# A change to a kernel

A Trainium2 kernel in raw Bass. Each change is traced through the code before it is run; then its result is given, and at the end why.

## The inputs

From the reference program:

~~~python
kernel_name = 'mk_vit_tower_d2_tok_img1024_r4_d17c4e'
~~~

The reference program's inputs, by name, type and shape:

~~~text
x: float32 [16, 3, 96, 96]
L0_tok_W: float32 [256, 768]
L0_tok_b: float32 [256]
L0_tok_cls_token: float32 [1, 1, 256]
L0_tok_pos_embed: float32 [1, 37, 256]
L0_attn_W_kv: float32 [256, 64]
L0_attn_g_kv: float32 [64]
L0_attn_W_kdec: float32 [64, 256]
L0_attn_W_vdec: float32 [64, 256]
L0_attn_W_q: float32 [256, 128]
L0_attn_W_qdec: float32 [128, 256]
L0_attn_W_krope: float32 [256, 512]
L0_attn_W_qrope: float32 [128, 512]
L0_attn_W_o: float32 [256, 256]
L0_ffn_shared_up: float32 [1, 256, 1024]
L0_ffn_shared_down: float32 [1, 1024, 256]
L0_ffn_routed_up: float32 [8, 256, 1024]
L0_ffn_routed_down: float32 [8, 1024, 256]
L0_ffn_router_w: float32 [256, 8]
L1_attn_w_in: float32 [256, 256]
L1_attn_w_x: float32 [256, 96]
L1_attn_w_dt: float32 [64, 256]
L1_attn_b_dt: float32 [256]
L1_attn_A_log: float32 [256, 16]
L1_attn_Dp: float32 [256]
L1_ffn_gate_weight: float32 [64, 256]
L1_ffn_e_bias: float32 [64]
L1_ffn_w1: float32 [64, 128, 256]
L1_ffn_w2: float32 [64, 256, 128]
L1_ffn_w3: float32 [64, 128, 256]
L1_ffn_shared_gate: float32 [256, 256]
L1_ffn_shared_up: float32 [256, 256]
L1_ffn_shared_down: float32 [256, 256]
~~~

## The kernel

This version passes the check below. Parts that the changes do not touch are left out, as marked.

~~~python
from contextlib import ExitStack
import numpy as np
import concourse.bass as bass
from concourse import mybir
F32 = mybir.dt.float32
BF16 = mybir.dt.bfloat16
ALU = mybir.AluOpType
ACT = mybir.ActivationFunctionType
AX = mybir.AxisListType
P = 128
B = 16
T = 37
NT = B * T
NTILE = -(-NT // P)
ROWS = [min(P, NT - P * t) for t in range(NTILE)]
NPAD = NTILE * P
HALF = NT // 2
D = 256
KP = 768 // P
LN_EPS = 1e-5
RMS_EPS = 1e-6
NH, HD, RD = 16, 16, 32
R_KV, R_Q = 64, 128
SCALE = float(HD + RD) ** -0.5
IMGS = 3
GR = IMGS * T
GROUPS = [(g * GR, min(GR, NT - g * GR)) for g in range(-(-NT // GR))]
NG = len(GROUPS)
MASKED = -1e30
SCR_ROPE = 16 * NT + NG * NH * 32 + 4 * NT + 2 * NT + 4 * P
E0, F0 = 9, 1024
FT0 = F0 // P
K0 = 2
SLOTS0 = 2
SHARED = SLOTS0
TS = 2 * P
ITEMS0 = (K0 * NT + (E0 - 1) * (TS - 1)) // TS
CHUNKS = -(-NT // TS)
NS = 16
R_DT = 64
DT_MIN, DT_MAX = 0.001, 0.1
E1, F1 = 66, 128
NR1, NGRP, TOPG, TOPK = 64, 8, 4, 8
CAP = 256
SCALE1 = 2.5
SLOTS1 = 3
NI = 72
W1C = 2 * 2 * F1 + D
REMOVED = -3e38
def vit_tower(nc, A, out):
    ctx = ExitStack()
    with ctx:
        def sb(name, shape, dt=F32):
            return ctx.enter_context(nc.sbuf_tensor(name, shape, dt))
        def sem(name):
            return ctx.enter_context(nc.semaphore(name))
        PS = ctx.enter_context(nc.psum_tensor("PS", [P, 8, 512], F32))
# ... lines 58 to 70 left out
        before = sb("before", [P, 8, 8])
# ... lines 72 to 82 left out
        b_dt = sb("b_dt", [P, 2])
# ... lines 84 to 88 left out
        SCR = 22800
        scratch = sb("scratch", [P, SCR])
        def views(*shapes):
            at, out_ = 0, []
            for rows, shape in shapes:
                n = int(np.prod(shape))
                v = scratch[0:rows, at:at + n]
                if len(shape) > 1:
                    names = "abcd"[:len(shape)]
                    v = v.rearrange(f"p ({' '.join(names)}) -> p {' '.join(names)}",
                                    **{c: s for c, s in zip(names[1:], shape[1:])})
                out_.append(v)
                at += n
            assert at <= SCR, at
            return out_
# ... lines 104 to 127 left out
        by_expert = nc.dram_tensor("by_expert", (ITEMS0 + SLOTS0, 2, P, D), F32, kind="Internal").ap()
# ... lines 129 to 148 left out
        BA = 4
        (u, dt, dtu, spa, spb, bT, cT, dtl, inpT, rest, barA, hs, hc, du) = views(
            (P, (2, NT)), (P, (2, NT)), (P, (2, NT)), (P, (2, NT)), (P, (2, NT)),
            (NS, (NT,)), (NS, (NT,)), (R_DT, (NT,)), (NS, (NT,)), (NS, (2, NT)),
            (P, (BA, NT)), (P, (2, NT)), (P, (4, NT)), (P, (2, NT)))
        inp3 = sb("inp3", [96, NT], BF16)
        c3 = sb("c3", [96, NT], BF16)
        mid_b = sb("mid_b", [NS, NT], BF16)
# ... lines 157 to 187 left out
        dve_step = sem("dve_step")
# ... lines 189 to 218 left out
        u_mm, u_ready, dtl_mm, dtl_ready = sem("u_mm"), sem("u_ready"), sem("dtl_mm"), sem("dtl_ready")
        b_mm, b_ready, c_mm, c_ready = sem("b_mm"), sem("b_ready"), sem("c_mm"), sem("c_ready")
        dt_mm, sp_abs, sp_ln, sp_max = sem("dt_mm"), sem("sp_abs"), sem("sp_ln"), sem("sp_max")
        dt_ready, dtu_ready, a_exp, a_ready = sem("dt_ready"), sem("dtu_ready"), sem("a_exp"), sem("a_ready")
        c3_ready, inp3_ready = sem("c3_ready"), sem("inp3_ready")
        g_mm, inp_ready, ring_ready, du_ready = sem("g_mm"), sem("inp_ready"), sem("ring_ready"), sem("du_ready")
        barA_ready, ib_mm, cb_mm, scanned = sem("barA_ready"), sem("ib_mm"), sem("cb_mm"), sem("scanned")
        hc_ready, hc_used, yscan_mm = sem("hc_ready"), sem("hc_used"), sem("yscan_mm")
        r1_mm, sig_ready, chosen_ready, pos_mm = sem("r1_mm"), sem("sig_ready"), sem("chosen_ready"), sem("pos_mm")
        w1_in = [sem(f"w1_in{s}") for s in range(SLOTS1)]
        count_mm, active_ready, place_mm, onehot_ready, lists_mm, lists_ready = (
            sem(n) for n in ("count_mm", "active_ready", "place_mm", "onehot_ready", "lists_mm", "lists_ready"))
        gu_mm, silu_ready, hT_ready = sem("gu_mm"), sem("silu_ready"), sem("hT_ready")
        y1_mm, y1_taken, out_done = sem("y1_mm"), sem("y1_taken"), sem("out_done")
        block = ctx.enter_context(nc.Block())
        YG = [(0, 1), (2, 3), (4,)]
        def spread_keys(copy, g, j):
            c0, rows = GROUPS[g]
            r = slice(32 * j, 32 * j + 32)
            return copy(keys[g % 2][r, :, j, 0:rows], qk[r, 1, :, :, c0:c0 + rows].rearrange("p m a n -> p (m a) n"))
        @block.sync
        def _(sp):
            for k in range(KP):
                sp.dma_start(patches[:, k, :], A["patchesT"][k]).then_inc(patch_in[k], 16)
                sp.dma_start(wtok[:, k, :], A["W_tok"][k]).then_inc(patch_in[k], 16)
            sp.dma_start(rowsel, A["rowsel"]).then_inc(pos_in, 16)
            sp.dma_start(posb, A["posb"]).then_inc(pos_in, 16)
            sp.dma_start(ident[:, :], A["ident"]).then_inc(ident_in, 16)
            for dst, name in ((wkv[:, :, :], "wkv"), (wq[:, :, :], "wq"), (g_kv[:, :], "g_kv"),
                              (ones64[:, :], "ones64"), (wkac, "wkac"), (cosT[:, :], "cosT"),
                              (sinT[:, :], "sinT"), (wvdec[:, :], "wvdec"), (wo[:, :, :], "wo"),
                              (maskb[:, :, :], "maskb"), (identb[:, :], "identb")):
                sp.dma_start(dst, A[name]).then_inc(attn_in, 16)
            sp.wait_ge(embed_mm, NTILE)
            for dst, name in ((wqa, "wqa"), (wqb, "wqb"), (wkar, "wkar"), (wkbr, "wkbr")):
                sp.dma_start(dst, A[name]).then_inc(attn2_in, 16)
            for dst, name in ((rw0[:, :, :], "rw0"), (gw1[:, :, :], "gw1"), (e_bias[:, :], "e_bias"),
                              (before[:, :, :], "before"), (onesb[:, :], "onesb"), (upperb[:, :], "upperb"),
                              (validb[:, :], "validb"), (upto[:, :], "upto"), (place[:, :], "place"),
                              (numbers[:, :], "numbers")):
                sp.dma_start(dst, A[name]).then_inc(route_in, 16)
            for dst, name in ((w_in[:, :, :], "w_in"), (w_x[:, :, :], "w_x"), (w_dt[:, :], "w_dt"),
                              (b_dt[:, :], "b_dt"), (a_log[:, :, :], "a_log"), (d_p[:, :], "d_p"),
                              (sel[:, :, :], "sel")):
                sp.dma_start(dst, A[name]).then_inc(scan_in, 16)
            sp.dma_start(w0dn[:, SHARED], A["w0dn"][0]).then_inc(dn_in[SHARED], 16)
            sp.wait_ge(rope_mm, 8)
            sp.dma_start(w0up[:, SHARED], A["w0up"][0]).then_inc(up_in[SHARED], 16)
            for s in range(2):
                sp.dma_start(w1s[:, s, :], A["w1"][NR1 + s]).then_inc(w1_in[s], 16)
            sp.wait_ge(items_ready, 1)
            iters0 = sp.value_load(items[0:1, ITEMS0 + SLOTS0:ITEMS0 + SLOTS0 + 1], min_val=2, max_val=ITEMS0 // SLOTS0)
            for s in range(SLOTS0):
                e = sp.value_load(items[0:1, s:s + 1], min_val=1, max_val=E0 - 1)
                sp.dma_start(w0up[:, s], A["w0up"][e]).then_inc(up_in[s], 16)
                sp.dma_start(w0dn[:, s], A["w0dn"][e]).then_inc(dn_in[s], 16)
            with sp.Fori(0, iters0 - 1) as i:
                for s in range(SLOTS0):
                    e = sp.value_load(items[0:1, bass.ds(i * SLOTS0 + (SLOTS0 + s), 1)], min_val=1, max_val=E0 - 1)
                    sp.wait_ge(up_mm, i * (SLOTS0 * 4) + (FT0 + (s + 1) * 4))
                    sp.dma_start(w0up[:, s], A["w0up"][e]).then_inc(up_in[s], 16)
                    sp.wait_ge(y_mm, i * SLOTS0 + (3 + s + 1))
                    sp.dma_start(w0dn[:, s], A["w0dn"][e]).then_inc(dn_in[s], 16)
            sp.wait_ge(lists_ready, 1)
            iters = sp.value_load(lists[0:1, 2 * NI:2 * NI + 1], min_val=2, max_val=-(-NR1 // SLOTS1))
            for s in range(SLOTS1):
                if s < 2:
                    sp.wait_ge(y1_mm, 3 * (s + 1))
                e = sp.value_load(lists[0:1, s:s + 1], min_val=0, max_val=NR1 - 1)
                sp.dma_start(w1s[:, s, :], A["w1"][e]).then_inc(w1_in[s], 16)
            with sp.Fori(0, iters - 1) as i:
                for s in range(SLOTS1):
                    e = sp.value_load(lists[0:1, bass.ds(i * SLOTS1 + (SLOTS1 + s), 1)], min_val=0, max_val=NR1 - 1)
                    sp.wait_ge(y1_mm, i * (SLOTS1 * 3) + (6 + (s + 1) * 3))
                    sp.dma_start(w1s[:, s, :], A["w1"][e]).then_inc(w1_in[s], 16)
            for t in range(NTILE):
                sp.wait_ge(y1_taken, iters * (3 * SLOTS1) + (6 + t // 2 + 1))
                sp.dma_start(out[t * P:t * P + ROWS[t], :], h[0:ROWS[t], t, :]).then_inc(out_done, 16)
            sp.wait_ge(out_done, 16 * NTILE)
        @block.gpsimd
        def _(pool):
            nc.gpsimd.memset(vpad[:, :, :, HD:32], 0.0).then_inc(v_ones, 1)
            nc.gpsimd.memset(zeros[:, :], 0.0).then_inc(zeros_ready, 1)
            pool.wait_ge(embed_mm, NTILE)
            nc.gpsimd.memset(keys[0], 0.0)
            for idx in range(8):
                which, m = idx // 4, idx % 4
                pool.wait_ge(rope_read, idx + 1)
                r = rt[:, idx % 2]
                nc.gpsimd.tensor_tensor(qk[:, which, m, 0, :], r[:, 0, :], r[:, 1, :], ALU.subtract)
                nc.gpsimd.tensor_tensor(qk[:, which, m, 1, :], r[:, 2, :], r[:, 3, :], ALU.add).then_inc(rope_done, 1)
            pool.wait_ge(rope_mm, 8)
            pool.wait_ge(kvn_ready, 1)
            nc.gpsimd.memset(keys[1], 0.0).then_inc(keys_zero, 1)
            pool.wait_ge(keys_zero, 1)
            pool.wait_ge(zeros_ready, 1)
            rows_by_expert = by_expert.rearrange("i j p d -> (i j p) d")
            part = (ITEMS0 + SLOTS0) * TS // SLOTS0
# ... lines 317 to 319 left out
            for u in range(2 * NG):
                rows = GROUPS[u // 2][1]
                x = u % 2
                pool.wait_ge(sums_ready, u + 1)
                nc.gpsimd.tensor_tensor(prob[0:rows, u % 3, :, 0:rows], prob[0:rows, u % 3, :, 0:rows],
                                        rsum[0:rows, 8 * x:8 * x + 8].unsqueeze(2).broadcast_to([rows, 8, rows]),
                                        ALU.mult).then_inc(p_ready, 1)
            pool.wait_ge(items_ready, 1)
            iters0 = pool.value_load(items[0:1, ITEMS0 + SLOTS0:ITEMS0 + SLOTS0 + 1], min_val=2, max_val=ITEMS0 // SLOTS0)
            for s in range(SLOTS0):
                pool.wait_ge(y_out[s], 16)
            pool.wait_ge(slots_ready, 1)
            for t in range(NTILE):
                for k in range(K0):
                    nc.gpsimd.indirect_dma_start(
                        rows_by_expert, bass.IndirectOffsetOnAxis(ap=slots[0:ROWS[t], k, t:t + 1], axis=0),
                        xn[0:ROWS[t], t, :], None).then_inc(sorted_out, 16)
            pool.wait_ge(sorted_out, 16 * NTILE * K0)
            for s in range(SLOTS0):
                pool.dma_start(xe[:, s, :].rearrange("p (j d) -> p j d", j=2),
                               by_expert[s].rearrange("j p d -> p j d")).then_inc(xe_in[s], 16)
            with pool.Fori(0, iters0) as i:
                for s in range(SLOTS0):
                    pool.wait_ge(xeT_mm, i * SLOTS0 + (s + 1))
                    pool.dma_start(xe[:, s, :].rearrange("p (j d) -> p j d", j=2),
                                   by_expert[i * SLOTS0 + (SLOTS0 + s)].rearrange("j p d -> p j d")).then_inc(xe_in[s], 16)
                    pool.wait_ge(y_taken, i * SLOTS0 + (6 + s + 1))
                    pool.dma_start(by_expert[i * SLOTS0 + s].rearrange("j p d -> p j d"),
                                   ysb[:, s, :].rearrange("p (j d) -> p j d", j=2)).then_inc(y_out[s], 16)
            for s in range(SLOTS0):
                pool.wait_ge(xe_in[s], iters0 * 16 + 16)
            for s in range(SLOTS0):
                pool.wait_ge(y_out[s], iters0 * 16 + 16)
            pool.sem_inc(y_all_out, 1)
            pool.wait_ge(y_all_out, 1)
            for t in range(NTILE):
                for k in range(K0):
                    nc.gpsimd.indirect_dma_start(
                        yg[0:ROWS[t], k, t, :], None, rows_by_expert,
                        bass.IndirectOffsetOnAxis(ap=slots[0:ROWS[t], k, t:t + 1], axis=0)).then_inc(yg_in[t], 16)
        @block.scalar
        def _(act):
            steps = [0]
            def link(ins):
                steps[0] += 1
                ins.then_inc(act_step, 1)
                act.wait_ge(act_step, steps[0])
            def layernorm(l):
                act.wait_ge(var_ready, l + 1)
                nc.scalar.activation(std[:, :], mv[:, :, 1], ACT.Sqrt, bias=LN_EPS).then_inc(std_ready, 1)
                act.wait_ge(xT_mm, l + 1)
                nc.scalar.copy(xT[:, 1, :], PS[:, 2:4, :].rearrange("p b n -> p (b n)")[:, 0:NPAD]).then_inc(xT_hi, 1)
            layernorm(0)
            act.wait_ge(qc_mm, 1)
            nc.scalar.copy(qc.rearrange("p (b n) -> p b n", b=2), PS[:, 2:4, 0:HALF]).then_inc(qc_ready, 1)
            act.wait_ge(kv_ready, 1)
            nc.scalar.activation(sq, kv_sb, ACT.Square).then_inc(sq_ready, 1)
            act.wait_ge(ms_mm, 1)
            nc.scalar.activation(rms.rearrange("p (b n) -> p b n", b=2), PS[0:R_KV, 4:6, 0:HALF], ACT.Sqrt,
                                 bias=RMS_EPS).then_inc(rms_ready, 1)
            act.wait_ge(v_ones, 1)
            for i in range(NG // 2):
# ... lines 382 to 392 left out
            def keys_of(g):
                if g >= 2:
                    act.wait_ge(s_mm, 2 * g - 2)
                spread_keys(nc.scalar.copy, g, 0)
                spread_keys(nc.scalar.copy, g, 1).then_inc(keys_act, 1)
            def exps(u):
                rows = GROUPS[u // 2][1]
                p = prob[0:rows, u % 3, :, 0:rows]
                act.wait_ge(s_shift, u + 1)
                nc.scalar.activation(p, p, ACT.Exp, scale=SCALE).then_inc(exp_ready, 1)
                if u % 2 and u // 2 + 2 < NG:
                    keys_of(u // 2 + 2)
# ... lines 405 to 429 left out
            act.wait_ge(r0_shift, 1)
            nc.scalar.activation(lg0[:, :, :], lg0[:, :, :], ACT.Exp).then_inc(r0_exp, 1)
            for f in range(FT0):
                z = f % 2
# ... lines 434 to 445 left out
            act.wait_ge(scan_in, 7 * 16)
            nc.scalar.activation(a_neg[:, :, :], a_log[:, :, :], ACT.Exp).then_inc(a_exp, 1)
            act.wait_ge(u_mm, 1)
            for c in range(2):
                last = nc.scalar.copy(u[:, c, :].rearrange("p (b n) -> p b n", b=2), PS[:, 2 * c:2 * c + 2, 0:HALF])
            last.then_inc(u_ready, 1)
            act.wait_ge(dtl_mm, 1)
            nc.scalar.copy(dtl.rearrange("p (b n) -> p b n", b=2), PS[0:R_DT, 4:6, 0:HALF]).then_inc(dtl_ready, 1)
            act.wait_ge(b_mm, 1)
            nc.scalar.copy(bT.rearrange("p (b n) -> p b n", b=2), PS[0:NS, 6:8, 0:HALF]).then_inc(b_ready, 1)
            act.wait_ge(c_mm, 1)
            nc.scalar.copy(cT.rearrange("p (b n) -> p b n", b=2), PS[0:NS, 4:6, 0:HALF]).then_inc(c_ready, 1)
            act.wait_ge(sp_max, 1)
            link(nc.scalar.activation(spa, spb, ACT.Abs))
            link(nc.scalar.activation(spa, spa, ACT.Exp, scale=-1.0))
            nc.scalar.activation(spa, spa, ACT.Ln, bias=1.0).then_inc(sp_ln, 1)
            act.wait_ge(dt_ready, 1)
            act.wait_ge(a_ready, 1)
            act.wait_ge(ring_ready, 1)
            for n in range(NS):
                for c in range(2):
                    k = 2 * n + c
                    if k >= BA:
                        act.wait_ge(scanned, k - BA + 1)
                    nc.scalar.activation(barA[:, k % BA, :].rearrange("p (b t) -> p b t", b=B)[:, :, 1:T],
                                         dt[:, c, :].rearrange("p (b t) -> p b t", b=B)[:, :, 1:T], ACT.Exp,
                                         scale=a_neg[:, c, n:n + 1]).then_inc(barA_ready, 1)
            layernorm(3)
            act.wait_ge(r1_mm, 1)
            nc.scalar.activation(scores[:, :, :].rearrange("p t e -> p (t e)"), PS[:, 7, 0:NTILE * NR1],
                                 ACT.Sigmoid).then_inc(sig_ready, 1)
            def silu_of(x):
                for n in range(2):
                    act.wait_ge(gu_mm, x * 2 + (n + 1))
                    nc.scalar.activation(silu_g[:, n, :], PS[:, 2 * n, 0:HALF], ACT.Silu).then_inc(silu_ready, 1)
# ... lines 481 to 488 left out
        def _(dve):
            steps = [0]
            def step(ins):
                steps[0] += 1
                ins.then_inc(dve_step, 1)
            def settle():
                dve.wait_ge(dve_step, steps[0])
            def link(ins):
                step(ins)
                settle()
            def layernorm(l):
                for t in range(NTILE):
                    step(nc.vector.bn_stats(stats[:, t, :], h[:, t, :]))
                settle()
                for t in range(NTILE):
                    last = nc.vector.bn_aggr(mv[:, t, :], stats[:, t, :])
                last.then_inc(var_ready, 1)
                dve.wait_ge(std_ready, l + 1)
                link(nc.vector.reciprocal(rstd[:, :], std[:, :]))
                for t in range(NTILE):
                    nc.vector.tensor_scalar(xn[:, t, :], h[:, t, :], mv[:, t, 0:1], rstd[:, t:t + 1],
                                            ALU.subtract, ALU.mult).then_inc(xn_ready, 1)
                dve.wait_ge(xT_mm, l + 1)
                nc.vector.tensor_copy(xT[:, 0, :], PS[:, 0:2, :].rearrange("p b n -> p (b n)")[:, 0:NPAD]).then_inc(xT_lo, 1)
            def rank_of(score):
                sj = score.unsqueeze(2).broadcast_to([P, NTILE, 8, 8])
                se = score.unsqueeze(3).broadcast_to([P, NTILE, 8, 8])
                step(nc.vector.tensor_tensor(cmp_gt[:, :, :, :], sj, se, ALU.is_gt))
                link(nc.vector.tensor_tensor(cmp_eq[:, :, :, :], sj, se, ALU.is_equal))
                link(nc.vector.tensor_tensor(cmp_eq[:, :, :, :].rearrange("p t e j -> p t (e j)"),
                                             cmp_eq[:, :, :, :].rearrange("p t e j -> p t (e j)"),
                                             before[:, :, :].rearrange("p e j -> p (e j)").unsqueeze(1).broadcast_to([P, NTILE, 64]),
                                             ALU.mult))
                link(nc.vector.tensor_tensor(cmp_gt[:, :, :, :], cmp_gt[:, :, :, :], cmp_eq[:, :, :, :], ALU.add))
                link(nc.vector.tensor_reduce(rank[:, :, :], cmp_gt[:, :, :, :], AX.X, ALU.add))
# ... lines 524 to 540 left out
            def table(tab):
                return tab[:, :].unsqueeze(1).broadcast_to([P, 8, T])
# ... lines 543 to 553 left out
            def keys_of(g):
                if g >= 2:
                    dve.wait_ge(s_mm, 2 * g - 2)
                spread_keys(nc.vector.tensor_copy, g, 2)
                spread_keys(nc.vector.tensor_copy, g, 3).then_inc(keys_dve, 1)
# ... lines 559 to 562 left out
            def shift_scores(u):
# ... lines 564 to 566 left out
                S = PS[0:rows, 2 * x:2 * x + 2, 0:4 * GR].rearrange("p j (m n) -> p j m n", m=4)[:, :, :, 0:rows]
# ... lines 568 to 575 left out
            def sums(u):
                rows = GROUPS[u // 2][1]
                rs = rsum[0:rows, 8 * (u % 2):8 * (u % 2) + 8]
                dve.wait_ge(exp_ready, u + 1)
                if u >= 2:
                    dve.wait_ge(p_ready, u - 1)
                link(nc.vector.tensor_reduce(rs, prob[0:rows, u % 3, :, 0:rows], AX.X, ALU.add))
                nc.vector.reciprocal(rs, rs).then_inc(sums_ready, 1)
# ... lines 584 to 595 left out
            def over_e(v, n=8):
                return v[:, :].unsqueeze(2).broadcast_to([P, NTILE, n])
# ... lines 598 to 669 left out
            dve.wait_ge(a_exp, 1)
            nc.vector.tensor_scalar(a_neg[:, :, :], a_neg[:, :, :], -1.0, None, ALU.mult).then_inc(a_ready, 1)
            nc.vector.memset(barA.rearrange("p r (b t) -> p r b t", b=B)[:, :, :, 0:1], 0.0).then_inc(ring_ready, 1)
            def split3(parts, x):
                link(nc.vector.tensor_copy(parts[0:NS, :], x))
                link(nc.vector.tensor_tensor(rest[:, 0, :], x, parts[0:NS, :], ALU.subtract))
                link(nc.vector.tensor_copy(parts[32:32 + NS, :], rest[:, 0, :]))
                link(nc.vector.tensor_copy(mid_b[:, :], rest[:, 0, :]))
                link(nc.vector.tensor_tensor(rest[:, 1, :], rest[:, 0, :], mid_b[:, :], ALU.subtract))
                return nc.vector.tensor_copy(parts[64:64 + NS, :], rest[:, 1, :])
            dve.wait_ge(c_ready, 1)
            split3(c3, cT).then_inc(c3_ready, 1)
            dve.wait_ge(dt_mm, 1)
            for c in range(2):
                for n, bank in enumerate((2 * c, 2 * c + 1)):
                    last = nc.vector.tensor_scalar(spb[:, c, n * HALF:(n + 1) * HALF], PS[:, bank, 0:HALF],
                                                   b_dt[:, c:c + 1], None, ALU.add)
            last.then_inc(sp_max, 1)
            dve.wait_ge(sp_max, 1)
            dve.wait_ge(sp_ln, 1)
            link(nc.vector.tensor_scalar(spb, spb, 0.0, None, ALU.max))
            link(nc.vector.tensor_tensor(spa, spa, spb, ALU.add))
            nc.vector.tensor_scalar(dt, spa, DT_MAX - DT_MIN, DT_MIN, ALU.mult, ALU.add).then_inc(dt_ready, 1)
            dve.wait_ge(dt_ready, 1)
            dve.wait_ge(u_ready, 1)
            nc.vector.tensor_tensor(dtu, dt, u, ALU.mult).then_inc(dtu_ready, 1)
            for c in range(2):
                last = nc.vector.tensor_scalar(du[:, c, :], u[:, c, :], d_p[:, c:c + 1], None, ALU.mult)
            last.then_inc(du_ready, 1)
            dve.wait_ge(g_mm, 1)
            dve.wait_ge(b_ready, 1)
            nc.vector.tensor_tensor(inpT.rearrange("p (b n) -> p b n", b=2), PS[0:NS, 6:8, 0:HALF],
                                    bT.rearrange("p (b n) -> p b n", b=2), ALU.mult).then_inc(inp_ready, 1)
            dve.wait_ge(inp_ready, 1)
            split3(inp3, inpT).then_inc(inp3_ready, 1)
            IB = PS[:, 3:5, :].rearrange("p b n -> p (b n)")[:, 0:NT]
            CB = PS[:, 5:7, :].rearrange("p b n -> p (b n)")[:, 0:NT]
            for n in range(NS):
                dve.wait_ge(ib_mm, n + 1)
                for c in range(2):
                    k = 2 * n + c
                    dve.wait_ge(barA_ready, k + 1)
                    if k >= 2:
                        dve.wait_ge(hc_ready, k - 1)
                    nc.vector.tensor_tensor_scan(hs[:, c, :], barA[:, k % BA, :], IB, 0.0, ALU.mult, ALU.add).then_inc(scanned, 1)
                dve.wait_ge(cb_mm, n + 1)
                for c in range(2):
                    k = 2 * n + c
                    dve.wait_ge(scanned, k + 1)
                    if k >= 4:
                        dve.wait_ge(hc_used, k - 3)
                    nc.vector.tensor_tensor(hc[:, k % 4, :], hs[:, c, :], CB, ALU.mult).then_inc(hc_ready, 1)
            dve.wait_ge(yscan_mm, 1)
            for t in range(NTILE):
                step(nc.vector.tensor_tensor(h[0:ROWS[t], t, :], PS[0:ROWS[t], t // 2, (t % 2) * D:(t % 2 + 1) * D],
                                             h[0:ROWS[t], t, :], ALU.add))
            settle()
            layernorm(3)
            def hidden(x):
                for n in range(2):
                    dve.wait_ge(silu_ready, x * 2 + (n + 1))
                    nc.vector.tensor_tensor(hT1[:, n * HALF:(n + 1) * HALF], silu_g[:, n, :], PS[:, 2 * n + 1, 0:HALF],
                                            ALU.mult).then_inc(hT_ready, 1)
            def add_output(x, gate):
                for grp, tiles in enumerate(YG):
                    dve.wait_ge(y1_mm, x * 3 + (grp + 1))
                    dve.wait_ge(y1_taken, x * 3 + (grp + 1))
                    for t in tiles:
                        y = PS[0:ROWS[t], 4 + grp, (t % 2) * D:(t % 2 + 1) * D]
                        if gate is None:
                            last = nc.vector.tensor_tensor(h[0:ROWS[t], t, :], y, h[0:ROWS[t], t, :], ALU.add)
                        else:
                            last = nc.vector.scalar_tensor_tensor(h[0:ROWS[t], t, :], y, gate(t), h[0:ROWS[t], t, :],
                                                                  ALU.mult, ALU.add)
                    last.then_inc(y1_taken, 1)
# ... lines 745 to 750 left out
            for t in range(NTILE):
                for g in range(NGRP):
                    step(nc.vector.max(top8g[:, t * NGRP + g, :], sfc[:, t, 8 * g:8 * g + 8]))
            hidden(0)
            settle()
            link(nc.vector.tensor_tensor(gscore[:, :, :].rearrange("p t g -> p (t g)"), top8g[:, :, 0], top8g[:, :, 1], ALU.add))
            rank_of(gscore[:, :, :])
            link(nc.vector.tensor_scalar(gscore[:, :, :], rank[:, :, :], float(TOPG), None, ALU.is_lt))
            link(nc.vector.tensor_tensor(tmp[:, :, :].rearrange("p t (g e) -> p (t g) e", g=NGRP),
                                         sfc[:, :, :].rearrange("p t (g e) -> p (t g) e", g=NGRP),
                                         gscore[:, :, :].rearrange("p t g -> p (t g)").unsqueeze(2).broadcast_to([P, NTILE * NGRP, 8]),
# ... lines 762 to 773 left out
            step(nc.vector.tensor_scalar(active[:, :], PS[0:NR1, 6, 256:257], 0.0, None, ALU.is_gt))
            nc.vector.tensor_scalar(activeb[:, :], PS[0:NR1, 6, 256:257], 0.0, None, ALU.is_gt).then_inc(active_ready, 1)
            dve.wait_ge(place_mm, 1)
            link(nc.vector.tensor_copy(upto_n[:, :], PS[0:NR1, 6, 256:257]))
            nc.vector.tensor_scalar(onehot[:, :], place[:, :], upto_n[:, 0:1], active[:, 0:1], ALU.is_equal,
                                    ALU.mult).then_inc(onehot_ready, 1)
            link(nc.vector.tensor_tensor(scores[:, :, :], scores[:, :, :], chosen[:, :, :], ALU.mult))
            link(nc.vector.tensor_reduce(r5[:, :], scores[:, :, :], AX.X, ALU.add))
# ... lines 782 to 804 left out
        def _(pe):
            mm = nc.tensor.matmul
            def transpose_xn(l):
                if l == 0:
                    pe.wait_ge(ident_in, 16)
                for t in range(NTILE):
                    pe.wait_ge(xn_ready, NTILE * l + t + 1)
                    for c in range(2):
                        last = nc.tensor.transpose(PS[:, 2 * c + t // 4, (t % 4) * P:(t % 4 + 1) * P],
                                                   xn[:, t, c * P:(c + 1) * P], ident[:, :])
                last.then_inc(xT_mm, 1)
                pe.wait_ge(xT_lo, l + 1)
                pe.wait_ge(xT_hi, l + 1)
            def half(n):
                return slice(n * HALF, (n + 1) * HALF)
# ... lines 820 to 840 left out
            pe.wait_ge(qc_ready, 1)
            pe.wait_ge(attn2_in, 4 * 16)
            for idx in range(8):
                which, m, b0 = idx // 4, idx % 4, 4 * (idx % 2)
                if idx == 1:
                    pe.wait_ge(rms_ready, 1)
                if idx >= 2:
                    pe.wait_ge(rope_read, idx - 1)
                if idx == 4:
                    pe.wait_ge(kvn_ready, 1)
                for n in range(2):
                    if which == 0:
# ... lines 853 to 868 left out
            def scores_of(u):
# ... lines 870 to 876 left out
                for m in (2 * x, 2 * x + 1):
                    S = PS[0:rows, m, 0:4 * GR].rearrange("p (j n) -> p j n", j=4)[:, :, 0:rows]
# ... lines 879 to 882 left out
            def transpose_p(u):
                rows = GROUPS[u // 2][1]
                pe.wait_ge(p_ready, u + 1)
                for q in range(2):
                    k = 2 * u + q
                    if k >= 3:
                        pe.wait_ge(pt_ready, k - 2)
                    for y in range(4):
                        last = nc.tensor.transpose(PS[0:rows, 4 + k % 3, y * GR:y * GR + rows], prob[0:rows, u % 3, 4 * q + y, 0:rows],
                                                   ident[0:rows, 0:rows])
                    last.then_inc(pt_mm, 1)
            def times_v(u):
                g, x = divmod(u, 2)
                rows = GROUPS[g][1]
                if x == 0 and g:
                    pe.wait_ge(o_ready, g)
                pe.wait_ge(pt_ready, 2 * u + 2)
                for y in range(8):
                    m, j = 2 * x + y // 4, y % 4
                    last = mm(PS[32 * j:32 * j + 32, 7, m * GR:m * GR + rows], vpad[0:rows, g, 8 * x + y, :],
                              probT[0:rows, x, y, 0:rows], start=True, stop=True)
                last.then_inc(pv_mm, 1)
# ... lines 905 to 950 left out
            def transpose_item(s):
                for j in range(2):
                    for c in range(2):
                        last = nc.tensor.transpose(PS[:, 7, c * TS + j * P:c * TS + (j + 1) * P],
                                                   xe[:, s, j * D + c * P:j * D + (c + 1) * P], ident[:, :])
                last.then_inc(xeT_mm, 1)
# ... lines 957 to 988 left out
            pe.wait_ge(u_ready, 1)
            def project(bank, rows, w, done):
                for n in range(2):
                    for k in range(2):
                        last = mm(PS[0:rows, bank + n, 0:HALF], w_x[:, k, w:w + rows], u[:, k, half(n)], start=k == 0, stop=k == 1)
                last.then_inc(done, 1)
            project(4, R_DT, 0, dtl_mm)
            project(6, NS, R_DT, b_mm)
            pe.wait_ge(dtl_ready, 1)
            for c in range(2):
                for n in range(2):
                    last = mm(PS[:, 2 * c + n, 0:HALF], w_dt[:, c * P:(c + 1) * P], dtl[:, half(n)], start=True, stop=True)
            last.then_inc(dt_mm, 1)
            project(4, NS, R_DT + NS, c_mm)
            pe.wait_ge(b_ready, 1)
            pe.wait_ge(a_ready, 1)
            pe.wait_ge(dtu_ready, 1)
            for n in range(2):
                for k in range(2):
                    last = mm(PS[0:NS, 6 + n, 0:HALF], a_neg[:, k, :], dtu[:, k, half(n)], start=k == 0, stop=k == 1)
            last.then_inc(g_mm, 1)
            for bank in range(3):
                mm(PS[:, bank, :], zerosb[:, 0:P], zerosb[:, :], start=True, stop=False, skip_group_check=True)
            pe.wait_ge(du_ready, 1)
            def add_to_y(src, c):
                for t in range(NTILE):
                    last = mm(PS[0:ROWS[t], t // 2, (t % 2) * D + c * P:(t % 2) * D + (c + 1) * P],
                              src[:, t * P:t * P + ROWS[t]], ident[:, :], start=False, stop=False, skip_group_check=True)
                return last
            def broadcast(bank, row, n, done):
                mm(PS[:, bank, 0:512], sel[:, n, :], row[:, 0:512], start=True, stop=True)
                mm(PS[:, bank + 1, 0:NT - 512], sel[:, n, :], row[:, 512:NT], start=True, stop=True).then_inc(done, 1)
            for c in range(2):
                add_to_y(du[:, c, :], c)
            pe.wait_ge(c3_ready, 1)
            pe.wait_ge(inp3_ready, 1)
            for n in range(NS):
                if n:
                    pe.wait_ge(scanned, 2 * n)
                broadcast(3, inp3, n, ib_mm)
                if n:
                    pe.wait_ge(hc_ready, 2 * n)
                broadcast(5, c3, n, cb_mm)
                if n:
                    for c in range(2):
                        add_to_y(hc[:, (2 * (n - 1) + c) % 4, :], c).then_inc(hc_used, 1)
            pe.wait_ge(hc_ready, 2 * NS)
            for c in range(2):
                add_to_y(hc[:, (2 * (NS - 1) + c) % 4, :], c)
            for bank in range(3):
# ... lines 1039 to 1045 left out
            def expert_up(s, x):
                for n in range(2):
                    for j in range(2):
                        for c in range(2):
                            w = (2 * j + c) * F1
                            last = mm(PS[:, 2 * n + j, 0:HALF], w1s[:, s, w:w + F1], xT[:, c, half(n)], start=c == 0, stop=c == 1)
                    last.then_inc(gu_mm, 1)
            def expert_down(s, x):
                for grp, tiles in enumerate(YG):
                    pe.wait_ge(hT_ready, x * 2 + (1 if grp == 0 else 2))
                    pe.wait_ge(y1_taken, x * 3 + (grp + 1))
                    for t in tiles:
                        last = mm(PS[0:ROWS[t], 4 + grp, (t % 2) * D:(t % 2 + 1) * D],
                                  hT1[:, t * P:t * P + ROWS[t]], w1s[:, s, 4 * F1:4 * F1 + D], start=True, stop=True)
                    last.then_inc(y1_mm, 1)
            for x in range(2):
                pe.wait_ge(w1_in[x], 16)
                expert_up(x, x)
                expert_down(x, x)
# ... lines 1065 to 1082 left out
            iters = pe.value_load(lists[0:1, 2 * NI:2 * NI + 1], min_val=2, max_val=-(-NR1 // SLOTS1))
            with pe.Fori(0, iters) as i:
                for s in range(SLOTS1):
                    pe.wait_ge(w1_in[s], i * 16 + (32 if s < 2 else 16))
                    expert_up(s, None)
                    expert_down(s, i * SLOTS1 + (2 + s))
SCHEDULE = []
# ... lines 1090 to 1113 left out
    before = np.broadcast_to(np.tril(np.ones((8, 8), f), -1), (P, 8, 8))
# ... lines 1115 to 1124 left out
def rows_first(w, k=P):
    return w.reshape(w.shape[0] // k, k, w.shape[1]).transpose(1, 0, 2)
def head_quads(w, width, parts):
    o = np.zeros((w.shape[0], 4, 4, 32), w.dtype)
    w4 = w.reshape(w.shape[0], 4, 4, width)
    for (a, b), at in parts:
        o[:, :, :, at:at + b - a] = w4[:, :, :, a:b]
    return o.reshape(w.shape[0], 4, 128)
def kernel(**inputs):
    import concourse.bacc as bacc
    from concourse.bass_utils import run_bass_kernel_spmd
    I = {k: np.asarray(v) for k, v in inputs.items()}
# ... lines 1137 to 1176 left out
    def gated(w):
        return w.transpose(0, 2, 1).reshape(E1, 2, P, F1).transpose(0, 2, 1, 3).reshape(E1, P, 2 * F1)
# ... lines 1179 to 1182 left out
    for name, v in a.items():
        v = np.ascontiguousarray(v)
        arrays[f"in_{name}"] = v
        aps[name] = nc.dram_tensor(f"in_{name}", v.shape, mybir.dt.from_np(v.dtype), kind="ExternalInput").ap()
    out = nc.dram_tensor("out_0", (NT, D), F32, kind="ExternalOutput").ap()
# ... lines 1188 to 1191 left out
~~~

## The check

Each version is built for the chip and then run in the instruction-level simulator with its race detector on. The run must end, and the outputs must be finite and agree with the reference within bounds. A version can fail by a data race, a semaphore race, a deadlock, NaN or inf, wrong values, a read of memory that it has not written, or a refusal by the build. The simulator fills memory that was never written with NaN and refuses most reads of bytes that still belong to an earlier tile.

## Change 1, to the kernel above

~~~diff
--- before.py
+++ after.py
@@ -28,6 +28,7 @@
 NG = len(GROUPS)
 MASKED = -1e30
 SCR_ROPE = 16 * NT + NG * NH * 32 + 4 * NT + 2 * NT + 4 * P
+SCR_CB = (10 + 1 + 1 + 1 + 1 + 2 + 4 + 4 + 4 + 2) * NT
 E0, F0 = 9, 1024
 FT0 = F0 // P
 K0 = 2
@@ -43,7 +44,7 @@
 NR1, NGRP, TOPG, TOPK = 64, 8, 4, 8
 CAP = 256
 SCALE1 = 2.5
-SLOTS1 = 3
+SLOTS1 = 2
 NI = 72
 W1C = 2 * 2 * F1 + D
 REMOVED = -3e38
@@ -150,7 +151,8 @@
         (u, dt, dtu, spa, spb, bT, cT, dtl, inpT, rest, barA, hs, hc, du) = views(
             (P, (2, NT)), (P, (2, NT)), (P, (2, NT)), (P, (2, NT)), (P, (2, NT)),
             (NS, (NT,)), (NS, (NT,)), (R_DT, (NT,)), (NS, (NT,)), (NS, (2, NT)),
-            (P, (BA, NT)), (P, (2, NT)), (P, (4, NT)), (P, (2, NT)))
+            (P, (BA, NT)), (P, (2, 2, NT)), (P, (4, NT)), (P, (2, NT)))
+        cb_sb = scratch[:, SCR_CB:SCR_CB + 2 * NT].rearrange("p (b n) -> p b n", b=2)
         inp3 = sb("inp3", [96, NT], BF16)
         c3 = sb("c3", [96, NT], BF16)
         mid_b = sb("mid_b", [NS, NT], BF16)
@@ -219,10 +221,12 @@
         u_mm, u_ready, dtl_mm, dtl_ready = sem("u_mm"), sem("u_ready"), sem("dtl_mm"), sem("dtl_ready")
         b_mm, b_ready, c_mm, c_ready = sem("b_mm"), sem("b_ready"), sem("c_mm"), sem("c_ready")
         dt_mm, sp_abs, sp_ln, sp_max = sem("dt_mm"), sem("sp_abs"), sem("sp_ln"), sem("sp_max")
+        spexp_ready = sem("spexp_ready")
         dt_ready, dtu_ready, a_exp, a_ready = sem("dt_ready"), sem("dtu_ready"), sem("a_exp"), sem("a_ready")
         c3_ready, inp3_ready = sem("c3_ready"), sem("inp3_ready")
         g_mm, inp_ready, ring_ready, du_ready = sem("g_mm"), sem("inp_ready"), sem("ring_ready"), sem("du_ready")
         barA_ready, ib_mm, cb_mm, scanned = sem("barA_ready"), sem("ib_mm"), sem("cb_mm"), sem("scanned")
+        cb_ready, hcp_ready = sem("cb_ready"), sem("hcp_ready")
         hc_ready, hc_used, yscan_mm = sem("hc_ready"), sem("hc_used"), sem("yscan_mm")
         r1_mm, sig_ready, chosen_ready, pos_mm = sem("r1_mm"), sem("sig_ready"), sem("chosen_ready"), sem("pos_mm")
         w1_in = [sem(f"w1_in{s}") for s in range(SLOTS1)]
@@ -282,8 +286,7 @@
             sp.wait_ge(lists_ready, 1)
             iters = sp.value_load(lists[0:1, 2 * NI:2 * NI + 1], min_val=2, max_val=-(-NR1 // SLOTS1))
             for s in range(SLOTS1):
-                if s < 2:
-                    sp.wait_ge(y1_mm, 3 * (s + 1))
+                sp.wait_ge(y1_mm, 3 * (s + 1))
                 e = sp.value_load(lists[0:1, s:s + 1], min_val=0, max_val=NR1 - 1)
                 sp.dma_start(w1s[:, s, :], A["w1"][e]).then_inc(w1_in[s], 16)
             with sp.Fori(0, iters - 1) as i:
@@ -302,7 +305,7 @@
             pool.wait_ge(embed_mm, NTILE)
             nc.gpsimd.memset(keys[0], 0.0)
             for idx in range(8):
-                which, m = idx // 4, idx % 4
+                m, which = divmod(idx, 2)
                 pool.wait_ge(rope_read, idx + 1)
                 r = rt[:, idx % 2]
                 nc.gpsimd.tensor_tensor(qk[:, which, m, 0, :], r[:, 0, :], r[:, 1, :], ALU.subtract)
@@ -357,6 +360,13 @@
                     nc.gpsimd.indirect_dma_start(
                         yg[0:ROWS[t], k, t, :], None, rows_by_expert,
                         bass.IndirectOffsetOnAxis(ap=slots[0:ROWS[t], k, t:t + 1], axis=0)).then_inc(yg_in[t], 16)
+            for n in range(NS):
+                pool.wait_ge(cb_ready, n + 1)
+                pool.wait_ge(scanned, 2 * n + 2)
+                if n >= 2:
+                    pool.wait_ge(hc_used, 2 * (n - 2) + 2)
+                nc.gpsimd.tensor_tensor(hc[:, (2 * n + 1) % 4, :], hs[:, n % 2, 1, :], cb_sb[:, n % 2, :],
+                                        ALU.mult).then_inc(hcp_ready, 1)
         @block.scalar
         def _(act):
             steps = [0]
@@ -451,15 +461,20 @@
             last.then_inc(u_ready, 1)
             act.wait_ge(dtl_mm, 1)
             nc.scalar.copy(dtl.rearrange("p (b n) -> p b n", b=2), PS[0:R_DT, 4:6, 0:HALF]).then_inc(dtl_ready, 1)
+            act.wait_ge(dt_mm, 1)
+            for c in range(2):
+                nc.scalar.activation(spa[:, c, :].rearrange("p (b n) -> p b n", b=2), PS[:, 2 * c:2 * c + 2, 0:HALF], ACT.Abs,
+                                     bias=b_dt[:, c:c + 1]).then_inc(sp_abs, 1)
+            for c in range(2):
+                act.wait_ge(sp_abs, c + 1)
+                nc.scalar.activation(spa[:, c, :], spa[:, c, :], ACT.Exp, scale=-1.0).then_inc(spexp_ready, 1)
             act.wait_ge(b_mm, 1)
             nc.scalar.copy(bT.rearrange("p (b n) -> p b n", b=2), PS[0:NS, 6:8, 0:HALF]).then_inc(b_ready, 1)
             act.wait_ge(c_mm, 1)
             nc.scalar.copy(cT.rearrange("p (b n) -> p b n", b=2), PS[0:NS, 4:6, 0:HALF]).then_inc(c_ready, 1)
-            act.wait_ge(sp_max, 1)
-            link(nc.scalar.activation(spa, spb, ACT.Abs))
-            link(nc.scalar.activation(spa, spa, ACT.Exp, scale=-1.0))
-            nc.scalar.activation(spa, spa, ACT.Ln, bias=1.0).then_inc(sp_ln, 1)
-            act.wait_ge(dt_ready, 1)
+            act.wait_ge(spexp_ready, 2)
+            for c in range(2):
+                nc.scalar.activation(spa[:, c, :], spa[:, c, :], ACT.Ln, bias=1.0).then_inc(sp_ln, 1)
             act.wait_ge(a_ready, 1)
             act.wait_ge(ring_ready, 1)
             for n in range(NS):
@@ -467,9 +482,16 @@
                     k = 2 * n + c
                     if k >= BA:
                         act.wait_ge(scanned, k - BA + 1)
+                    if n == 0:
+                        act.wait_ge(dt_ready, c + 1)
                     nc.scalar.activation(barA[:, k % BA, :].rearrange("p (b t) -> p b t", b=B)[:, :, 1:T],
                                          dt[:, c, :].rearrange("p (b t) -> p b t", b=B)[:, :, 1:T], ACT.Exp,
                                          scale=a_neg[:, c, n:n + 1]).then_inc(barA_ready, 1)
+                act.wait_ge(cb_mm, n + 1)
+                if n >= 2:
+                    act.wait_ge(hc_ready, n - 1)
+                    act.wait_ge(hcp_ready, n - 1)
+                nc.scalar.copy(cb_sb[:, n % 2, :], PS[:, 5:7, :].rearrange("p b n -> p (b n)")[:, 0:NT]).then_inc(cb_ready, 1)
             layernorm(3)
             act.wait_ge(r1_mm, 1)
             nc.scalar.activation(scores[:, :, :].rearrange("p t e -> p (t e)"), PS[:, 7, 0:NTILE * NR1],
@@ -673,29 +695,29 @@
             def split3(parts, x):
                 link(nc.vector.tensor_copy(parts[0:NS, :], x))
                 link(nc.vector.tensor_tensor(rest[:, 0, :], x, parts[0:NS, :], ALU.subtract))
-                link(nc.vector.tensor_copy(parts[32:32 + NS, :], rest[:, 0, :]))
+                step(nc.vector.tensor_copy(parts[32:32 + NS, :], rest[:, 0, :]))
                 link(nc.vector.tensor_copy(mid_b[:, :], rest[:, 0, :]))
                 link(nc.vector.tensor_tensor(rest[:, 1, :], rest[:, 0, :], mid_b[:, :], ALU.subtract))
                 return nc.vector.tensor_copy(parts[64:64 + NS, :], rest[:, 1, :])
-            dve.wait_ge(c_ready, 1)
-            split3(c3, cT).then_inc(c3_ready, 1)
-            dve.wait_ge(dt_mm, 1)
             for c in range(2):
-                for n, bank in enumerate((2 * c, 2 * c + 1)):
-                    last = nc.vector.tensor_scalar(spb[:, c, n * HALF:(n + 1) * HALF], PS[:, bank, 0:HALF],
-                                                   b_dt[:, c:c + 1], None, ALU.add)
-            last.then_inc(sp_max, 1)
-            dve.wait_ge(sp_max, 1)
-            dve.wait_ge(sp_ln, 1)
-            link(nc.vector.tensor_scalar(spb, spb, 0.0, None, ALU.max))
-            link(nc.vector.tensor_tensor(spa, spa, spb, ALU.add))
-            nc.vector.tensor_scalar(dt, spa, DT_MAX - DT_MIN, DT_MIN, ALU.mult, ALU.add).then_inc(dt_ready, 1)
-            dve.wait_ge(dt_ready, 1)
+                dve.wait_ge(sp_abs, c + 1)
+                step(nc.vector.tensor_scalar(spb[:, c, :].rearrange("p (b n) -> p b n", b=2), PS[:, 2 * c:2 * c + 2, 0:HALF],
+                                             b_dt[:, c:c + 1], 0.0, ALU.add, ALU.max))
+            settle()
+            nc.vector.tensor_scalar(spb, spb, DT_MAX - DT_MIN, DT_MIN, ALU.mult, ALU.add).then_inc(sp_max, 1)
             dve.wait_ge(u_ready, 1)
-            nc.vector.tensor_tensor(dtu, dt, u, ALU.mult).then_inc(dtu_ready, 1)
             for c in range(2):
                 last = nc.vector.tensor_scalar(du[:, c, :], u[:, c, :], d_p[:, c:c + 1], None, ALU.mult)
             last.then_inc(du_ready, 1)
+            dve.wait_ge(c_ready, 1)
+            split3(c3, cT).then_inc(c3_ready, 1)
+            dve.wait_ge(sp_max, 1)
+            for c in range(2):
+                dve.wait_ge(sp_ln, c + 1)
+                nc.vector.scalar_tensor_tensor(dt[:, c, :], spa[:, c, :], DT_MAX - DT_MIN, spb[:, c, :], ALU.mult,
+                                               ALU.add).then_inc(dt_ready, 1)
+                dve.wait_ge(dt_ready, c + 1)
+                nc.vector.tensor_tensor(dtu[:, c, :], dt[:, c, :], u[:, c, :], ALU.mult).then_inc(dtu_ready, 1)
             dve.wait_ge(g_mm, 1)
             dve.wait_ge(b_ready, 1)
             nc.vector.tensor_tensor(inpT.rearrange("p (b n) -> p b n", b=2), PS[0:NS, 6:8, 0:HALF],
@@ -703,22 +725,19 @@
             dve.wait_ge(inp_ready, 1)
             split3(inp3, inpT).then_inc(inp3_ready, 1)
             IB = PS[:, 3:5, :].rearrange("p b n -> p (b n)")[:, 0:NT]
-            CB = PS[:, 5:7, :].rearrange("p b n -> p (b n)")[:, 0:NT]
             for n in range(NS):
                 dve.wait_ge(ib_mm, n + 1)
                 for c in range(2):
                     k = 2 * n + c
                     dve.wait_ge(barA_ready, k + 1)
-                    if k >= 2:
-                        dve.wait_ge(hc_ready, k - 1)
-                    nc.vector.tensor_tensor_scan(hs[:, c, :], barA[:, k % BA, :], IB, 0.0, ALU.mult, ALU.add).then_inc(scanned, 1)
-                dve.wait_ge(cb_mm, n + 1)
-                for c in range(2):
-                    k = 2 * n + c
-                    dve.wait_ge(scanned, k + 1)
-                    if k >= 4:
-                        dve.wait_ge(hc_used, k - 3)
-                    nc.vector.tensor_tensor(hc[:, k % 4, :], hs[:, c, :], CB, ALU.mult).then_inc(hc_ready, 1)
+                    if n >= 2:
+                        dve.wait_ge((hc_ready, hcp_ready)[c], n - 1)
+                    nc.vector.tensor_tensor_scan(hs[:, n % 2, c, :], barA[:, k % BA, :], IB, 0.0, ALU.mult, ALU.add).then_inc(scanned, 1)
+                dve.wait_ge(cb_ready, n + 1)
+                dve.wait_ge(scanned, 2 * n + 1)
+                if n >= 2:
+                    dve.wait_ge(hc_used, 2 * (n - 2) + 1)
+                nc.vector.tensor_tensor(hc[:, (2 * n) % 4, :], hs[:, n % 2, 0, :], cb_sb[:, n % 2, :], ALU.mult).then_inc(hc_ready, 1)
             dve.wait_ge(yscan_mm, 1)
             for t in range(NTILE):
                 step(nc.vector.tensor_tensor(h[0:ROWS[t], t, :], PS[0:ROWS[t], t // 2, (t % 2) * D:(t % 2 + 1) * D],
@@ -751,10 +770,10 @@
             for t in range(NTILE):
                 for g in range(NGRP):
                     step(nc.vector.max(top8g[:, t * NGRP + g, :], sfc[:, t, 8 * g:8 * g + 8]))
-            hidden(0)
             settle()
             link(nc.vector.tensor_tensor(gscore[:, :, :].rearrange("p t g -> p (t g)"), top8g[:, :, 0], top8g[:, :, 1], ALU.add))
             rank_of(gscore[:, :, :])
+            hidden(0)
             link(nc.vector.tensor_scalar(gscore[:, :, :], rank[:, :, :], float(TOPG), None, ALU.is_lt))
             link(nc.vector.tensor_tensor(tmp[:, :, :].rearrange("p t (g e) -> p (t g) e", g=NGRP),
                                          sfc[:, :, :].rearrange("p t (g e) -> p (t g) e", g=NGRP),
@@ -841,12 +860,13 @@
             pe.wait_ge(qc_ready, 1)
             pe.wait_ge(attn2_in, 4 * 16)
             for idx in range(8):
-                which, m, b0 = idx // 4, idx % 4, 4 * (idx % 2)
+                m, which = divmod(idx, 2)
+                b0 = 4 * which
                 if idx == 1:
                     pe.wait_ge(rms_ready, 1)
                 if idx >= 2:
                     pe.wait_ge(rope_read, idx - 1)
-                if idx == 4:
+                if idx == 1:
                     pe.wait_ge(kvn_ready, 1)
                 for n in range(2):
                     if which == 0:
@@ -993,18 +1013,18 @@
                         last = mm(PS[0:rows, bank + n, 0:HALF], w_x[:, k, w:w + rows], u[:, k, half(n)], start=k == 0, stop=k == 1)
                 last.then_inc(done, 1)
             project(4, R_DT, 0, dtl_mm)
-            project(6, NS, R_DT, b_mm)
             pe.wait_ge(dtl_ready, 1)
             for c in range(2):
                 for n in range(2):
                     last = mm(PS[:, 2 * c + n, 0:HALF], w_dt[:, c * P:(c + 1) * P], dtl[:, half(n)], start=True, stop=True)
             last.then_inc(dt_mm, 1)
+            project(6, NS, R_DT, b_mm)
             project(4, NS, R_DT + NS, c_mm)
             pe.wait_ge(b_ready, 1)
             pe.wait_ge(a_ready, 1)
-            pe.wait_ge(dtu_ready, 1)
-            for n in range(2):
-                for k in range(2):
+            for k in range(2):
+                pe.wait_ge(dtu_ready, k + 1)
+                for n in range(2):
                     last = mm(PS[0:NS, 6 + n, 0:HALF], a_neg[:, k, :], dtu[:, k, half(n)], start=k == 0, stop=k == 1)
             last.then_inc(g_mm, 1)
             for bank in range(3):
@@ -1027,12 +1047,15 @@
                     pe.wait_ge(scanned, 2 * n)
                 broadcast(3, inp3, n, ib_mm)
                 if n:
-                    pe.wait_ge(hc_ready, 2 * n)
+                    pe.wait_ge(cb_ready, n)
                 broadcast(5, c3, n, cb_mm)
                 if n:
+                    pe.wait_ge(hc_ready, n)
+                    pe.wait_ge(hcp_ready, n)
                     for c in range(2):
                         add_to_y(hc[:, (2 * (n - 1) + c) % 4, :], c).then_inc(hc_used, 1)
-            pe.wait_ge(hc_ready, 2 * NS)
+            pe.wait_ge(hc_ready, NS)
+            pe.wait_ge(hcp_ready, NS)
             for c in range(2):
                 add_to_y(hc[:, (2 * (NS - 1) + c) % 4, :], c)
             for bank in range(3):
@@ -1083,7 +1106,7 @@
             iters = pe.value_load(lists[0:1, 2 * NI:2 * NI + 1], min_val=2, max_val=-(-NR1 // SLOTS1))
             with pe.Fori(0, iters) as i:
                 for s in range(SLOTS1):
-                    pe.wait_ge(w1_in[s], i * 16 + (32 if s < 2 else 16))
+                    pe.wait_ge(w1_in[s], i * 16 + 32)
                     expert_up(s, None)
                     expert_down(s, i * SLOTS1 + (2 + s))
 SCHEDULE = []
~~~

### Trace

1. Hunks in order.
 - `SCR_CB` is a new offset. `SLOTS1` goes 3 to 2, so `w1s` slots, `w1_in` and iteration counts change.
 - `hs` becomes `(2, 2, NT)`, and `cb_sb` is a new slice of `scratch`.
 - New semaphores: `spexp_ready`, `cb_ready`, `hcp_ready`.
 - SP waits on `y1_mm` for every first-round slot.
 - Pool: rope index order is interleaved, and there is a new odd-half product loop writing `hc`.
 - ACT: softplus is split by c and moved up, `dt_ready` is waited per half, and banks 5-6 are copied to `cb_sb`.
 - DVE: `split3` has one `step`, softplus is rearranged, and scans go into a double `hs` with only the even product left. `hidden(0)` is moved.
 - PE: rope order, projection order, g loop order, scan waits and the `w1_in` wait change.

2. Does `cb_sb` overlap the scan views? NT = 592. The views sum to 10 + 4 + 2 + 4 + 4 + 4 + 2 = 30 NT = 17760 elements, and `SCR_CB` is 30 NT = 17760. `cb_sb` ends at 18944, below `SCR` = 22800, so the regions abut. The slice bypasses the assert but stays inside the tensor. The `views` helper accepts three dimensions (`p a b c`), so `hs[:, n % 2, c, :]` is well formed. Other phases' views of scratch are left out.

3. Rope order. The old `b0 = 4 * (idx % 2)` and the new `b0 = 4 * which` with `which = idx % 2` give the same banks: 0, 4, 0, 4. Pool uses the same `divmod(idx, 2)`, so q and k land in matching `qk` slots. The first key product is now idx 1, and the `kvn_ready` wait moved to idx 1 with it. Could this lock? It would only if DVE made kvn after reading rope idx 1. That DVE code is left out and shows no edit, so nothing printed settles its position. `rt` and `rope_read` use idx only on Pool, and so does `rope_read` on PE.

4. Projection reorder. dtl goes to banks 4-5 and u was read out of banks 0-3 before `u_ready`, which PE waits on. dt goes to banks 0-3 after `dtl_ready`, b to banks 6-7, and c to banks 4-5, whose dtl reader finished at `dtl_ready`. ACT waits in the order `dtl_mm`, `dt_mm`, `b_mm`, `c_mm`, the same as PE's order, so no cycle arises.

5. Do ACT and DVE meet in a PSUM bank? ACT Abs c=0 reads banks 0-1 and increments `sp_abs` to 1. DVE c=0 then reads banks 0-1 while ACT c=1 reads banks 2-3, and DVE c=1 waits for 2. The PSUM page of the Trainium skill makes even two reads of one bank × quadrant a collision, and these pairs never share a bank. `b_dt` is covered by ACT's `scan_in, 7 * 16`, which DVE inherits through `sp_abs`.

6. Softplus values. spa = ln(1 + exp(-|x|)) and spb = max(x,0)·R + DT_MIN. dt = spa·R + spb, with R = DT_MAX - DT_MIN, equals the old value. Exp waits `sp_abs`, c+1. Ln waits `spexp_ready, 2`. The in-place spb scaling follows `settle()`, and dt waits `sp_max` and `sp_ln, c + 1`. dtu waits `dt_ready, c + 1`. ACT's exponentials wait `dt_ready` 1 then 2 at n = 0, which later trips inherit. The removed whole wait loses nothing.

7. g product. With k outermost, banks 6 and 7 each hold one open group: start at k=0, add at k=1. Distinct banks do not clear each other's bits. `dtu_ready` is 1 then 2. The later zeroing of banks 0-2 sits behind `dtu_ready` 2, which follows both engines' reads of banks 0-3.

8. `split3`: the copy to `parts[32:48]` is only stepped. The next copy writes `mid_b` and reads the same `rest`, so it needs nothing from it; the link after that waits for both counts. Between the c3 call's last copy (reading `rest[:, 1]`) and the second call's write stand waits on later DVE operations (`dt_ready`, `inp_ready`) in a strict FIFO engine. That closes the reuse.

9. Scan loop, n = 0. PE broadcasts IB and CB. ACT makes barA 0 and 1, waits `cb_mm` 1, copies banks 5-6 to slot 0, and `cb_ready` = 1. DVE scans twice (`scanned` 2), waits `cb_ready` 1 and `scanned` 1, and writes hc 0. Pool waits `cb_ready` 1 and `scanned` 2 and writes hc 1.
 n = 1: PE waits `scanned` 2 to overwrite IB and `cb_ready` 1 to overwrite CB. It then waits `hc_ready` 1 and `hcp_ready` 1 and adds hc 0 and 1, giving `hc_used` 2.
 n = 2: ACT needs `scanned` 1 and 2 for barA slots 0 and 1, then `hc_ready` 1 and `hcp_ready` 1 before `cb_sb` slot 0. DVE overwrites hs[0] half 0 after `hc_ready` 1 and half 1 after `hcp_ready` 1. hc 0 needs `hc_used` 1, hc 1 needs 2.

10. Middle and last trips. At n = 8, hc slot 0 needs `hc_used` 13. Adds of trip 6 take the count from 12 to 14, the first being c=0, so 13 frees slot 0 and 14 frees Pool's slot 1. At n = 15 the waits are `hc_used` 27 and 28, reached at PE trip 14. PE trip 14 needs only products of trip 13. PE ends on `hc_ready` 16 and `hcp_ready` 16. Each semaphore has a single incrementing engine with ordered increments.

11. Could the four engines lock? CB n needs `cb_ready` n, which needs CB n-1 and products n-3. Adds of n-1 need products n-1, which need `cb_ready` n and uses of n-3. Every dependency points to a lower trip or an earlier step of the same one. Pool reaches its loop after the `yg` gathers, which do not depend on the scan.

12. Legality. Pool reads `hs` and `cb_sb` and writes `hc`, all SBUF; the PSUM operand went to ACT. The Pool instruction has no cross-core input from a previous Pool one. Later bank reuse: bank 5-6 reads by ACT precede `cb_ready` 16, hence hc products, hence PE's end.

13. `hidden(0)` after `rank_of`: it needs only `silu_ready` 1 and 2, produced by PE and ACT without rank results. The `settle()` still stands before gscore, and `rank_of` ends with a link before `is_lt`.

14. Two slots. x = 2 + 2i + s. The SP reload waits y1_mm 6i + 6 + 3(s+1), exactly that item's end. The first reloads wait 3 and 6. PE waits `w1_in` 16i + 32: 16 preload plus 16 first reload at i=0. The last output wait is 6·iters + 6 + group + 1; with three initial `y1_taken` grants, the last item's group 0 brings 7 + 6·iters, which matches. 64 experts give at most 32 trips, 66 items, inside `NI` = 72. The iteration count arithmetic lies in omitted lines (kernel and shape_constants partly left out).

15. Forecast. No printed line yields a fault. The riskiest new access is Pool's read of `hs[:, n % 2, 1, :]` against DVE's rewrite two trips later. It is closed by `dve.wait_ge((hc_ready, hcp_ready)[c], n - 1)`. Residual risk is the unseen kvn position, scratch neighbours and slot-count arithmetic. The version should pass.

Verdict before the run: it passes the check (chance of passing: 85 in 100).

### Result

The version passed the check.

## Why change 1 passed

A near version failed with a data race:

~~~text
PsumBankConflict: PSUM bank conflict (core 0): Activation READ(PS) and the earlier DVE READ(PS) both use PSUM bank 0, partitions 0-31, and nothing orders them: the earlier instruction is DVE instruction #270 and engine Activation is only synchronized with DVE instructions through #267.
[cut]
~~~

From that version to this one:

~~~diff
--- before.py
+++ after.py
@@ -490,4 +490,5 @@
                 act.wait_ge(cb_mm, n + 1)
                 if n >= 2:
+                    act.wait_ge(hc_ready, n - 1)
                     act.wait_ge(hcp_ready, n - 1)
                 nc.scalar.copy(cb_sb[:, n % 2, :], PS[:, 5:7, :].rearrange("p b n -> p (b n)")[:, 0:NT]).then_inc(cb_ready, 1)
@@ -699,6 +700,6 @@
                 link(nc.vector.tensor_tensor(rest[:, 1, :], rest[:, 0, :], mid_b[:, :], ALU.subtract))
                 return nc.vector.tensor_copy(parts[64:64 + NS, :], rest[:, 1, :])
-            dve.wait_ge(dt_mm, 1)
             for c in range(2):
+                dve.wait_ge(sp_abs, c + 1)
                 step(nc.vector.tensor_scalar(spb[:, c, :].rearrange("p (b n) -> p b n", b=2), PS[:, 2 * c:2 * c + 2, 0:HALF],
                                              b_dt[:, c:c + 1], 0.0, ALU.add, ALU.max))
@@ -725,5 +726,4 @@
             split3(inp3, inpT).then_inc(inp3_ready, 1)
             IB = PS[:, 3:5, :].rearrange("p b n -> p (b n)")[:, 0:NT]
-            CB = PS[:, 5:7, :].rearrange("p b n -> p (b n)")[:, 0:NT]
             for n in range(NS):
                 dve.wait_ge(ib_mm, n + 1)
@@ -734,9 +734,9 @@
                         dve.wait_ge((hc_ready, hcp_ready)[c], n - 1)
                     nc.vector.tensor_tensor_scan(hs[:, n % 2, c, :], barA[:, k % BA, :], IB, 0.0, ALU.mult, ALU.add).then_inc(scanned, 1)
-                dve.wait_ge(cb_mm, n + 1)
+                dve.wait_ge(cb_ready, n + 1)
                 dve.wait_ge(scanned, 2 * n + 1)
                 if n >= 2:
                     dve.wait_ge(hc_used, 2 * (n - 2) + 1)
-                nc.vector.tensor_tensor(hc[:, (2 * n) % 4, :], hs[:, n % 2, 0, :], CB, ALU.mult).then_inc(hc_ready, 1)
+                nc.vector.tensor_tensor(hc[:, (2 * n) % 4, :], hs[:, n % 2, 0, :], cb_sb[:, n % 2, :], ALU.mult).then_inc(hc_ready, 1)
             dve.wait_ge(yscan_mm, 1)
             for t in range(NTILE):
@@ -1048,8 +1048,8 @@
                 broadcast(3, inp3, n, ib_mm)
                 if n:
-                    pe.wait_ge(hc_ready, n)
                     pe.wait_ge(cb_ready, n)
                 broadcast(5, c3, n, cb_mm)
                 if n:
+                    pe.wait_ge(hc_ready, n)
                     pe.wait_ge(hcp_ready, n)
                     for c in range(2):
~~~

The place that could most easily break is the softplus, where ACT and DVE both read the dt product in banks 0-3. ACT waits `dt_mm` and reads `PS[:, 2 * c:2 * c + 2, 0:HALF]` for Abs. DVE reads the same pair for `spb`. Here `dve.wait_ge(sp_abs, c + 1)` holds DVE back until ACT's Abs of that half is complete. DVE may read banks 0-1 while ACT reads 2-3, which are different banks.

The near version has `dve.wait_ge(dt_mm, 1)` instead, so both engines start on one PE signal and nothing orders their reads. Its message names Activation and DVE reads of PSUM bank 0. DVE #270 is likely the c=0 `tensor_scalar` into `spb`, and the Activation read likely the c=0 Abs.

The rule comes from the message and from the Trainium skill's page on PSUM: two engines may not touch one bank and quadrant at once, reads included.

The near version has the same pattern in the scan: DVE reads `CB` after `cb_mm` while ACT copies banks 5-6 after the same signal. This version gives DVE `cb_sb` after `cb_ready`, so only ACT reads those banks there. No shown message reports that second pair (not run on its own).

The trace in hindsight. The forecast was right. Step 5 decided it: it treated two reads of one bank as a collision and closed the pairs with the `sp_abs` waits. Step 12 closed the other place briefly, noting that the PSUM operand of the product went to ACT. Steps 9 to 11 carry the rings, and their counts hold: 13 and 14 at n = 8, 27 and 28 at n = 15. The sums 30 NT = 17760 and 18944 hold, as does 7 + 6·iters.

Steps 2, 3 and 14 rested partly on left-out lines: other scratch views, the kvn position, the initial grants and the trip count. The pass settles these for the simulated run, but shows nothing about the chip.

To carry over. When a change lets ScalarE and VectorE both read a matmul result from PSUM, list the bank pairs each reads after the shared PE signal and find the wait that orders one engine's read after the other's. Alternatively, confirm that one of them reads an SBUF copy.
